# A change to a kernel

A Trainium2 kernel in Tile for eight cores. Each change is traced through the code before it is run; then its result is given, and at the end why.

## The inputs

From the reference program:

~~~python
kernel_name = 'mk_prb_d1_jaxref_r4_87b623'
~~~

The reference program's inputs, by name, type and shape, before any split over the cores:

~~~text
L0_attn_x: bfloat16 [16, 512, 256]
L0_attn_Wq: bfloat16 [256, 256]
L0_attn_bq: bfloat16 [256]
L0_attn_Wk: bfloat16 [256, 256]
L0_attn_bk: bfloat16 [256]
L0_attn_Wv: bfloat16 [256, 256]
L0_attn_bv: bfloat16 [256]
L0_attn_Wo: bfloat16 [256, 256]
L0_attn_bo: bfloat16 [256]
L0_ffn_gate_w: bfloat16 [8, 256]
L0_ffn_beta: bfloat16 [8]
L0_ffn_gate_proj_w: bfloat16 [8, 256, 512]
L0_ffn_up_proj_w: bfloat16 [8, 256, 512]
L0_ffn_down_proj_w: bfloat16 [8, 512, 256]
L0_ffn_shared_gate_w: bfloat16 [1, 256, 512]
L0_ffn_shared_up_w: bfloat16 [1, 256, 512]
L0_ffn_shared_down_w: bfloat16 [1, 512, 256]
~~~

## The kernel

This version passes the check below.

~~~python
import concourse.bass as bass
import concourse.tile as tile
from concourse.ap import dram_disjoint_views
from concourse import mybir
BF = mybir.dt.bfloat16
F32 = mybir.dt.float32
I32 = mybir.dt.int32
AF = mybir.ActivationFunctionType
OP = mybir.AluOpType
AX = mybir.AxisListType
PSUM = bass.MemoryType.PSUM
def input_shard_spec():
    return {"L0_attn_x": (("core_a", "core_b", "hbm"), None, None)}
def kernel(tc, ins, outs):
    nc = tc.nc
    x = ins["L0_attn_x"]
    out = outs[0]
    NT = 8
    with (
        tc.tile_pool(name="const", bufs=1) as cp,
        tc.tile_pool(name="wt", bufs=1) as wp,
        tc.tile_pool(name="act", bufs=1) as ap_,
        tc.tile_pool(name="work", bufs=3) as work,
        tc.tile_pool(name="big", bufs=2) as big,
        tc.tile_pool(name="ps2", bufs=2, space=PSUM) as ps2,
        tc.tile_pool(name="ps1", bufs=4, space=PSUM) as ps1,
    ):
        xs = ap_.tile([128, NT, 256], BF, name="xs")
        xv = x[:, :, :].rearrange("b (j p) d -> p (b j) d", p=128)
        for h in range(4):
            nc.sync.dma_start(out=xs[:, 2 * h:2 * h + 2, :], in_=xv[:, 2 * h:2 * h + 2, :])
        wn = {}
        for n in ("Wq", "Wk", "Wv", "Wo"):
            t = wp.tile([128, 2, 256], BF, name="n" + n)
            nc.sync.dma_start(out=t[:], in_=ins["L0_attn_" + n][:, :].rearrange("(c p) i -> p c i", p=128))
            wn[n] = t
        gwn = cp.tile([8, 256], BF, name="gwn")
        nc.sync.dma_start(out=gwn[:], in_=ins["L0_ffn_gate_w"][:, :])
        bcol = {}
        for n in ("bq", "bk", "bv"):
            t = cp.tile([128, 2], BF, name=n)
            nc.sync.dma_start(out=t[:], in_=ins["L0_attn_" + n][:].rearrange("(c p) -> p c", p=128))
            bcol[n] = t
        bor = cp.tile([1, 256], BF, name="bor")
        nc.sync.dma_start(out=bor[:], in_=ins["L0_attn_bo"][:].rearrange("(o d) -> o d", o=1))
        betab = cp.tile([1, 8], BF, name="betab")
        nc.sync.dma_start(out=betab[:], in_=ins["L0_ffn_beta"][:].rearrange("(o d) -> o d", o=1))
        wall = wp.tile([128, 9, 3072], BF, name="wall")
        for e in [8] + list(range(8)):
            g_ = ins["L0_ffn_shared_gate_w"][0] if e == 8 else ins["L0_ffn_gate_proj_w"][e]
            u_ = ins["L0_ffn_shared_up_w"][0] if e == 8 else ins["L0_ffn_up_proj_w"][e]
            d_ = ins["L0_ffn_shared_down_w"][0] if e == 8 else ins["L0_ffn_down_proj_w"][e]
            nc.sync.dma_start(out=wall[:, e, 0:1024].rearrange("p (k m) -> p k m", k=2), in_=g_.rearrange("(k p) m -> p k m", p=128))
            nc.sync.dma_start(out=wall[:, e, 1024:2048].rearrange("p (k m) -> p k m", k=2), in_=u_.rearrange("(k p) m -> p k m", p=128))
            nc.sync.dma_start(out=wall[:, e, 2048:3072].rearrange("p (k m) -> p k m", k=4), in_=d_.rearrange("(k p) m -> p k m", p=128))
        NSL = 23
        xg = nc.dram_tensor("xg_buf", [NSL * 128, 130], F32)
        yb = nc.dram_tensor("y_buf", [2048, 256], BF)
        zt = cp.tile([128, 130], F32, name="zt")
        nc.vector.memset(zt[:], 0.0)
        nc.vector.memset(zt[:, 129:130].bitcast(I32), 1 << 20)
        nc.scalar.dma_start(out=xg[:, :].rearrange("(i p) f -> p i f", p=128), in_=zt[:].unsqueeze(1).to_broadcast([128, NSL, 130]))
        def scatter(group, **kw):
            i = nc.gpsimd.indirect_dma_start(**kw).ins
            tc.declare_no_dep(i, group=group, reason="scatters of a group write distinct rows")
            tc.add_to_no_dep_group(group, i)
        ident = cp.tile([128, 128], BF, name="ident")
        nc.gpsimd.memset(ident[:], 0.0)
        nc.gpsimd.affine_select(out=ident[:], in_=ident[:], pattern=[[-1, 128]], compare_op=OP.not_equal,
                                fill=1.0, base=0, channel_multiplier=1)
        pidx = cp.tile([128, 1], I32, name="pidx")
        nc.gpsimd.iota(pidx[:], pattern=[[0, 1]], base=0, channel_multiplier=1)
        bit = cp.tile([128, 1], I32, name="bit")
        nc.vector.tensor_single_scalar(out=bit[:], in_=pidx[:], scalar=16, op=OP.bitwise_and)
        bitf = cp.tile([128, 1], F32, name="bitf")
        nc.vector.tensor_copy(out=bitf[:], in_=bit[:])
        msk = cp.tile([128, 2], F32, name="msk")
        nc.vector.tensor_scalar(out=msk[:, 1:2], in0=bitf[:], scalar1=0.25 / 16.0, scalar2=None, op0=OP.mult)
        nc.vector.tensor_scalar(out=msk[:, 0:1], in0=bitf[:], scalar1=-0.25 / 16.0, scalar2=0.25, op0=OP.mult, op1=OP.add)
        bqm = cp.tile([128, 2, 2], F32, name="bqm")
        for c in range(2):
            nc.vector.tensor_scalar(out=bqm[:, c, :], in0=msk[:], scalar1=bcol["bq"][:, c:c + 1], scalar2=None, op0=OP.mult)
        bkf = cp.tile([128, 2], F32, name="bkf")
        nc.vector.tensor_copy(out=bkf[:], in_=bcol["bk"][:])
        tri = cp.tile([128, 128], BF, name="tri")
        nc.gpsimd.memset(tri[:], 1.0)
        nc.gpsimd.affine_select(out=tri[:], in_=tri[:], pattern=[[1, 128]], compare_op=OP.is_gt, fill=0.0, base=0, channel_multiplier=-1)
        io8 = cp.tile([128, 8], I32, name="io8")
        nc.gpsimd.iota(io8[:], pattern=[[1, 8]], base=0, channel_multiplier=0)
        iof = cp.tile([128, 8], F32, name="iof")
        nc.vector.tensor_copy(out=iof[:], in_=io8[:])
        io128 = cp.tile([128, 8], F32, name="io128")
        nc.vector.tensor_scalar(out=io128[:], in0=iof[:], scalar1=128.0, scalar2=None, op0=OP.mult)
        iosl = cp.tile([1, NSL], I32, name="iosl")
        nc.gpsimd.iota(iosl[:], pattern=[[1, NSL]], base=0, channel_multiplier=0)
        ioslf = cp.tile([1, NSL], F32, name="ioslf")
        nc.vector.tensor_copy(out=ioslf[:], in_=iosl[:])
        zrow = cp.tile([1, 128], BF, name="zrow")
        nc.vector.memset(zrow[:], 0.0)
        ones = cp.tile([128, 128], BF, name="ones")
        nc.vector.memset(ones[:], 1.0)
        wT = {}
        for n in ("Wq", "Wk", "Wv", "Wo"):
            ps = ps1.tile([128, 2, 256], BF, name="pst", tag="b1")
            for k in range(2):
                for c in range(2):
                    nc.tensor.transpose(out=ps[:, k, c * 128:(c + 1) * 128], in_=wn[n][:, c, k * 128:(k + 1) * 128], identity=ident[:])
            t = wp.tile([128, 2, 256], BF, name="T" + n)
            nc.vector.tensor_copy(out=t[:], in_=ps[:])
            wT[n] = t
        psg = ps1.tile([128, 2, 8], BF, name="psg", tag="b1")
        for k in range(2):
            nc.tensor.transpose(out=psg[:, k, :], in_=gwn[:, k * 128:(k + 1) * 128], identity=ident[0:8, 0:8])
        gwT = cp.tile([128, 2, 8], BF, name="gwT")
        nc.vector.tensor_copy(out=gwT[:], in_=psg[:])
        mv = cp.tile([128, NT, 2], F32, name="mv")
        rstd = cp.tile([128, NT], F32, name="rstd")
        nmr = cp.tile([128, NT], F32, name="nmr")
        xrow = ap_.tile([128, NT, 2, 130], F32, name="xrow")
        xn = xrow[:, :, 0, 0:128].bitcast(BF)
        nc.gpsimd.iota(xrow[:, :, :, 129].bitcast(I32), pattern=[[256, NT], [1, 2]], base=0, channel_multiplier=2)
        xT = ap_.tile([128, 2, 1024], BF, name="xT")
        xnT = ap_.tile([128, 2, 1024], BF, name="xnT")
        for j in range(NT):
            st = work.tile([128, 6], F32, name="st")
            nc.vector.bn_stats(out=st[:], in_=xs[:, j, :])
            nc.vector.bn_aggr(out=mv[:, j, :], in_=st[:])
        epst = cp.tile([128, 1], F32, name="epst")
        nc.vector.memset(epst[:], 1e-5)
        nc.scalar.activation(out=rstd[:], in_=mv[:, :, 1], func=AF.Sqrt, bias=epst[:], scale=1.0)
        nc.vector.reciprocal(out=rstd[:], in_=rstd[:])
        for j in range(NT):
            nc.vector.tensor_scalar(out=xn[:, j, :], in0=xs[:, j, :], scalar1=mv[:, j, 0:1], scalar2=rstd[:, j:j + 1],
                                    op0=OP.subtract, op1=OP.mult)
            nc.gpsimd.tensor_copy(out=xrow[:, j, 1, 0:128], in_=xrow[:, j, 0, 0:128])
        for (src, dst) in ((xs, xT), (xn, xnT)):
            for hh in range(2):
                ps = ps1.tile([128, 2, 512], BF, name="pst", tag="b1")
                for k in range(2):
                    for jj in range(4):
                        nc.tensor.transpose(out=ps[:, k, jj * 128:(jj + 1) * 128], in_=src[:, hh * 4 + jj, k * 128:(k + 1) * 128], identity=ident[:])
                nc.vector.tensor_copy(out=dst[:, :, hh * 512:(hh + 1) * 512], in_=ps[:])
        gsum = cp.tile([128, 8], F32, name="gsum")
        psl = ps1.tile([128, NT, 8], F32, name="psl", tag="b1")
        pss = ps1.tile([128, 8], F32, name="pss", tag="b1")
        for k in range(2):
            nc.tensor.matmul(pss[:], lhsT=ones[:], rhs=gwT[:, k, :], start=(k == 0), stop=(k == 1))
        nc.vector.tensor_copy(out=gsum[:], in_=pss[:])
        for j in range(NT):
            for k in range(2):
                nc.tensor.matmul(psl[:, j, :], lhsT=xT[:, k, j * 128:(j + 1) * 128], rhs=gwT[:, k, :], start=(k == 0), stop=(k == 1))
        lg = cp.tile([128, NT, 8], F32, name="lg")
        nc.vector.tensor_tensor(out=lg[:], in0=gsum[:].unsqueeze(1).to_broadcast([128, NT, 8]),
                                in1=mv[:, :, 0:1].to_broadcast([128, NT, 8]), op=OP.mult)
        nc.vector.tensor_tensor(out=lg[:], in0=psl[:], in1=lg[:], op=OP.subtract)
        nc.vector.tensor_tensor(out=lg[:], in0=lg[:], in1=rstd[:].unsqueeze(2).to_broadcast([128, NT, 8]), op=OP.mult)
        psb = ps1.tile([128, 8], F32, name="psb", tag="b1")
        nc.tensor.matmul(psb[:], lhsT=ones[0:1, :], rhs=betab[:], start=True, stop=True)
        lb = cp.tile([128, NT, 8], F32, name="lb")
        bbt = cp.tile([128, 8], F32, name="bbt")
        nc.vector.tensor_copy(out=bbt[:], in_=psb[:])
        nc.vector.tensor_tensor(out=lb[:], in0=lg[:], in1=bbt[:].unsqueeze(1).to_broadcast([128, NT, 8]), op=OP.add)
        m8 = cp.tile([128, NT, 8], F32, name="m8")
        ix = cp.tile([128, NT, 8], mybir.dt.uint32, name="ix")
        for j in range(NT):
            nc.vector.max(out=m8[:, j, :], in_=lb[:, j, :])
            nc.vector.max_index(out=ix[:, j, :], in_max=m8[:, j, :], in_values=lb[:, j, :])
        ixf = cp.tile([128, NT, 2], F32, name="ixf")
        nc.vector.tensor_copy(out=ixf[:], in_=ix[:, :, 0:2])
        oh = cp.tile([128, NT, 2, 8], F32, name="oh")
        for k in range(2):
            nc.vector.tensor_tensor(out=oh[:, :, k, :], in0=iof[:].unsqueeze(1).to_broadcast([128, NT, 8]),
                                    in1=ixf[:, :, k:k + 1].to_broadcast([128, NT, 8]), op=OP.is_equal)
        mask = cp.tile([128, NT, 8], BF, name="mask")
        nc.vector.tensor_tensor(out=mask[:], in0=oh[:, :, 0, :], in1=oh[:, :, 1, :], op=OP.add)
        tmp = cp.tile([128, NT, 2, 8], F32, name="tmp")
        for k in range(2):
            nc.vector.tensor_tensor(out=tmp[:, :, k, :], in0=oh[:, :, k, :], in1=lg[:], op=OP.mult)
        lsel = cp.tile([128, NT, 2], F32, name="lsel")
        nc.vector.reduce_sum(out=lsel[:], in_=tmp[:], axis=AX.X)
        nc.scalar.activation(out=lsel[:], in_=lsel[:], func=AF.Tanh, scale=0.5)
        nc.vector.tensor_scalar(out=xrow[:, :, :, 128], in0=lsel[:], scalar1=0.5, scalar2=0.5, op0=OP.mult, op1=OP.add)
        pf = ps1.tile([128, NT, 8], F32, name="pf", tag="b1")
        nc.tensor.matmul(pf[:], lhsT=tri[:], rhs=mask[:], start=True, stop=False)
        for d in range(1, NT):
            nc.tensor.matmul(pf[:, d:NT, :], lhsT=ones[:], rhs=mask[:, 0:NT - d, :], start=False, stop=False, skip_group_check=True)
        nc.tensor.matmul(pf[:], lhsT=zrow[:], rhs=mask[0:1], start=False, stop=True)
        ptot = ps1.tile([128, 8], F32, name="ptot", tag="b1")
        for j in range(NT):
            nc.tensor.matmul(ptot[:], lhsT=ones[:], rhs=mask[:, j, :], start=(j == 0), stop=(j == NT - 1))
        gt = cp.tile([128, 8, 8], F32, name="gt")
        tot = cp.tile([128, 8], F32, name="tot")
        nc.vector.tensor_copy(out=tot[:], in_=ptot[:])
        nc.vector.tensor_tensor(out=gt[:], in0=tot[:].unsqueeze(2).to_broadcast([128, 8, 8]), in1=io128[:].unsqueeze(1).to_broadcast([128, 8, 8]), op=OP.is_gt)
        ntl = cp.tile([128, 8], F32, name="ntl")
        nc.vector.reduce_sum(out=ntl[:], in_=gt[:], axis=AX.X)
        onesf = cp.tile([128, 8], F32, name="onesf")
        nc.vector.memset(onesf[:], 1.0)
        cum = cp.tile([128, 8], F32, name="cum")
        nc.vector.tensor_tensor_scan(out=cum[:], data0=onesf[:], data1=ntl[:], initial=0.0, op0=OP.mult, op1=OP.add)
        base = cp.tile([128, 8], F32, name="base")
        nc.vector.tensor_tensor(out=base[:], in0=cum[:], in1=ntl[:], op=OP.subtract)
        slot = cp.tile([128, NT, 8], F32, name="slot")
        nc.vector.scalar_tensor_tensor(out=slot[:], in0=base[:].unsqueeze(1).to_broadcast([128, NT, 8]), scalar=128.0, in1=pf[:], op0=OP.mult, op1=OP.add)
        for k in range(2):
            nc.vector.tensor_tensor(out=tmp[:, :, k, :], in0=oh[:, :, k, :], in1=slot[:], op=OP.mult)
        posf = cp.tile([128, NT, 2], F32, name="posf")
        nc.vector.reduce_sum(out=posf[:], in_=tmp[:], axis=AX.X)
        posi = cp.tile([128, NT, 2], I32, name="posi")
        nc.vector.tensor_copy(out=posi[:], in_=posf[:])
        ge = cp.tile([1, NSL, 7], F32, name="ge")
        nc.vector.tensor_tensor(out=ge[:], in0=ioslf[:].unsqueeze(2).to_broadcast([1, NSL, 7]), in1=cum[0:1, 0:7].unsqueeze(1).to_broadcast([1, NSL, 7]), op=OP.is_ge)
        eidf = cp.tile([1, NSL], F32, name="eidf")
        nc.vector.reduce_sum(out=eidf[:], in_=ge[:], axis=AX.X)
        eid = cp.tile([1, NSL], I32, name="eid")
        nc.vector.tensor_copy(out=eid[:], in_=eidf[:])
        for j in range(NT):
            for k in range(2):
                scatter("xg", out=xg[:, :], out_offset=bass.IndirectOffsetOnAxis(ap=posi[:, j, k:k + 1].bitcast(mybir.dt.uint32), axis=0),
                                             in_=xrow[:, j, k, :], in_offset=None)
        kT = ap_.tile([128, 2, 1024], BF, name="kT")
        qz = ap_.tile([128, 2, 2, 2, 512], BF, name="qz", tag="qz")
        v1 = ap_.tile([128, NT, 16, 17], BF, name="v1")
        nc.gpsimd.memset(v1[:, :, :, 16:17], 1.0)
        for s in range(2):
            for c in range(2):
                ps = ps1.tile([128, 512], F32, name="psk", tag="b1")
                for k in range(2):
                    nc.tensor.matmul(ps[:], lhsT=wT["Wk"][:, k, c * 128:(c + 1) * 128], rhs=xnT[:, k, s * 512:(s + 1) * 512], start=(k == 0), stop=(k == 1))
                nc.scalar.activation(out=kT[:, c, s * 512:(s + 1) * 512], in_=ps[:], func=AF.Identity, bias=bkf[:, c:c + 1], scale=1.0)
                ps = ps1.tile([128, 512], F32, name="psq", tag="b1")
                for k in range(2):
                    nc.tensor.matmul(ps[:], lhsT=wT["Wq"][:, k, c * 128:(c + 1) * 128], rhs=xnT[:, k, s * 512:(s + 1) * 512], start=(k == 0), stop=(k == 1))
                for par in range(2):
                    nc.vector.tensor_scalar(out=qz[:, c, s, par, :], in0=ps[:], scalar1=msk[:, par:par + 1], scalar2=bqm[:, c, par:par + 1],
                                            op0=OP.mult, op1=OP.add)
        for j in range(NT):
            ps = ps1.tile([128, 256], F32, name="psv", tag="b1")
            for k in range(2):
                nc.tensor.matmul(ps[:], lhsT=xnT[:, k, j * 128:(j + 1) * 128], rhs=wT["Wv"][:, k, :], start=(k == 0), stop=(k == 1))
            nc.scalar.activation(out=v1[:, j, :, 0:16], in_=ps[:].rearrange("p (h d) -> p h d", h=16), func=AF.Copy)
        xb = ap_.tile([128, NT, 256], F32, name="xb")
        bvb = cp.tile([128, 2, 128], BF, name="bvb")
        nc.vector.tensor_copy(out=bvb[:], in_=bcol["bv"][:].unsqueeze(2).to_broadcast([128, 2, 128]))
        for s in range(2):
            psn = ps1.tile([128, 2], F32, name="psn", tag="b1")
            for c in range(2):
                for jj in range(4):
                    nc.tensor.matmul(psn[:, c:c + 1], lhsT=xn[:, s * 4 + jj, c * 128:(c + 1) * 128], rhs=ones[:, 0:1], start=(jj == 0), stop=(jj == 3))
            xsum = work.tile([128, 2], BF, name="xsum")
            nc.vector.tensor_copy(out=xsum[:], in_=psn[:])
            psv = ps1.tile([128, 2], F32, name="psvs", tag="b1")
            for c in range(2):
                for k in range(2):
                    nc.tensor.matmul(psv[:, c:c + 1], lhsT=wT["Wv"][:, k, c * 128:(c + 1) * 128], rhs=xsum[:, k:k + 1], start=(k == 0), stop=(k == 1))
            ev = work.tile([128, 2], F32, name="ev")
            nc.vector.scalar_tensor_tensor(out=ev[:], in0=bcol["bv"][:], scalar=512.0, in1=psv[:], op0=OP.mult, op1=OP.add)
            evb = work.tile([128, 2, 128], BF, name="evb")
            nc.vector.tensor_scalar(out=evb[:], in0=ev[:].unsqueeze(2).to_broadcast([128, 2, 128]), scalar1=1e-9, scalar2=None, op0=OP.mult)
            psx = ps1.tile([128, 256], F32, name="psx", tag="b1")
            nc.tensor.matmul(psx[:], lhsT=ones[0:1, :], rhs=bor[:], start=True, stop=False)
            for k in range(2):
                nc.tensor.matmul(psx[:], lhsT=bvb[:, k, :], rhs=wT["Wo"][:, k, :], start=False, stop=False)
                nc.tensor.matmul(psx[:], lhsT=evb[:, k, :], rhs=wT["Wo"][:, k, :], start=False, stop=(k == 1))
            for jj in range(4):
                nc.vector.tensor_tensor(out=xb[:, s * 4 + jj, :], in0=psx[:], in1=xs[:, s * 4 + jj, :], op=OP.add)
        acc = xb
        for s in range(2):
            for kt in range(4):
                j = s * 4 + kt
                nq = 256 if kt < 3 else 128
                Pp = Pc if kt else None
                Pc = big.tile([128, 2, 4, 2, 256], BF, name="Pc")
                for c in range(2):
                    for bb in range(2):
                        ps = ps2.tile([128, 2, 2, 256], F32, name="pssc", tag="b2")
                        for b2 in range(2):
                            b = bb * 2 + b2
                            nc.tensor.matmul(ps[:, b2, :, 0:nq], lhsT=kT[32 * b:32 * b + 32, c, j * 128:(j + 1) * 128],
                                             rhs=qz[32 * b:32 * b + 32, c, s, :, kt * 128:kt * 128 + nq], start=True, stop=True)
                        Pt = Pc[:, c, 2 * bb:2 * bb + 2, :, 0:nq]
                        nc.scalar.activation(out=Pt, in_=ps[:, :, :, 0:nq], func=AF.Exp)
                        Pd = Pc[:, c, 2 * bb:2 * bb + 2, :, 0:128].rearrange("p a b q -> p (a b) q")
                        nc.gpsimd.affine_select(out=Pd, in_=Pd, pattern=[[0, 4], [1, 128]], compare_op=OP.is_ge, fill=0.0, base=0, channel_multiplier=-1)
                        if kt < 3:
                            Pd = Pc[:, c, 2 * bb:2 * bb + 2, :, 128:256].rearrange("p a b q -> p (a b) q")
                            nc.gpsimd.affine_select(out=Pd, in_=Pd, pattern=[[0, 4], [-1, 128]], compare_op=OP.is_ge, fill=0.0, base=0, channel_multiplier=1)
                psa = ps1.tile([128, 16, 17], F32, name="psa", tag="b1")
                for h in range(16):
                    c, b, par = h // 8, (h % 8) // 2, h % 2
                    if kt > 0:
                        nc.tensor.matmul(psa[:, h, :], lhsT=Pp[:, c, b, par, 128:256], rhs=v1[:, j - 1, h, :], start=True, stop=False)
                    nc.tensor.matmul(psa[:, h, :], lhsT=Pc[:, c, b, par, 0:128], rhs=v1[:, j, h, :], start=(kt == 0), stop=True)
                rl = work.tile([128, 16], F32, name="rl")
                nc.vector.reciprocal(out=rl[:], in_=psa[:, :, 16])
                ctx = work.tile([128, 16, 16], BF, name="ctx")
                nc.vector.tensor_tensor(out=ctx[:], in0=psa[:, :, 0:16], in1=rl[:].unsqueeze(2).to_broadcast([128, 16, 16]), op=OP.mult)
                pst = ps1.tile([128, 2, 128], BF, name="pst", tag="b1")
                cf = ctx[:].rearrange("p h d -> p (h d)")
                for k in range(2):
                    nc.tensor.transpose(out=pst[:, k, :], in_=cf[:, k * 128:(k + 1) * 128], identity=ident[:])
                ctxT = work.tile([128, 2, 128], BF, name="ctxT")
                nc.vector.tensor_copy(out=ctxT[:], in_=pst[:])
                pso = ps1.tile([128, 256], F32, name="pso", tag="b1")
                for k in range(2):
                    nc.tensor.matmul(pso[:], lhsT=ctxT[:, k, :], rhs=wT["Wo"][:, k, :], start=(k == 0), stop=(k == 1))
                nc.vector.tensor_tensor(out=acc[:, j, :], in0=pso[:], in1=xb[:, j, :], op=OP.add)
        for s in range(2):
            hT = big.tile([128, 4, 512], BF, name="hT")
            for m in range(4):
                ps = ps2.tile([128, 2, 512], F32, name="psgu", tag="b2")
                for gi in range(2):
                    for k in range(2):
                        o = gi * 1024 + k * 512 + m * 128
                        nc.tensor.matmul(ps[:, gi, :], lhsT=wall[:, 8, o:o + 128], rhs=xnT[:, k, s * 512:(s + 1) * 512], start=(k == 0), stop=(k == 1))
                sg = work.tile([128, 512], BF, name="sg")
                nc.scalar.activation(out=sg[:], in_=ps[:, 0, :], func=AF.Tanh, scale=0.5)
                t1 = work.tile([128, 512], BF, name="t1")
                nc.vector.scalar_tensor_tensor(out=t1[:], in0=sg[:], scalar=1.0, in1=ps[:, 0, :], op0=OP.add, op1=OP.mult)
                nc.vector.scalar_tensor_tensor(out=hT[:, m, :], in0=t1[:], scalar=0.5, in1=ps[:, 1, :], op0=OP.mult, op1=OP.mult)
            for jj in range(4):
                j = s * 4 + jj
                ps = ps1.tile([128, 256], F32, name="psd", tag="b1")
                for m in range(4):
                    nc.tensor.matmul(ps[:], lhsT=hT[:, m, jj * 128:(jj + 1) * 128], rhs=wall[:, 8, 2048 + m * 256:2048 + (m + 1) * 256], start=(m == 0), stop=(m == 3))
                nc.vector.tensor_tensor(out=acc[:, j, :], in0=ps[:], in1=acc[:, j, :], op=OP.add)
        xgt = ap_.tile([128, NSL, 130], F32, name="xgt")
        xgr = xg[:, :].rearrange("(i p) f -> p i f", p=128)
        for i0 in range(0, NSL, 4):
            i1 = min(NSL, i0 + 4)
            nc.sync.dma_start(out=xgt[:, i0:i1, :], in_=xgr[:, i0:i1, :])
        PE = mybir.EngineType.PE
        _, ev = nc.values_load_multi_w_load_instructions(eid[:], engines=(PE,), min_val=0, max_val=7,
                                                         skip_runtime_bounds_check_because="a count of seven comparisons lies in 0..7")
        for i in range(NSL):
            pst = ps1.tile([128, 2, 128], BF, name="pst", tag="b1")
            xv_ = xgt[:, i, 0:128].bitcast(BF)
            for k in range(2):
                nc.tensor.transpose(out=pst[:, k, :], in_=xv_[:, k * 128:(k + 1) * 128], identity=ident[:])
            xgT = work.tile([128, 2, 128], BF, name="xgT")
            nc.vector.tensor_copy(out=xgT[:], in_=pst[:])
            ps = ps2.tile([128, 2, 4, 128], F32, name="psgu", tag="b2")
            for gi in range(2):
                for m in range(4):
                    for k in range(2):
                        o = gi * 1024 + k * 512 + m * 128
                        nc.tensor.matmul(ps[:, gi, m, :], lhsT=wall[:, bass.ds(ev[i], 1), o:o + 128].rearrange("p o m -> p (o m)"), rhs=xgT[:, k, :], start=(k == 0), stop=(k == 1))
            sg = work.tile([128, 4, 128], BF, name="sg")
            nc.scalar.activation(out=sg[:], in_=ps[:, 0], func=AF.Silu)
            hT = work.tile([128, 4, 128], BF, name="hTr")
            nc.vector.tensor_tensor(out=hT[:], in0=ps[:, 1], in1=sg[:], op=OP.mult)
            pd = ps1.tile([128, 256], F32, name="psd", tag="b1")
            for m in range(4):
                o = 2048 + m * 256
                nc.tensor.matmul(pd[:], lhsT=hT[:, m, :], rhs=wall[:, bass.ds(ev[i], 1), o:o + 256].rearrange("p o m -> p (o m)"), start=(m == 0), stop=(m == 3))
            yt = work.tile([128, 256], BF, name="yt")
            nc.scalar.activation(out=yt[:], in_=pd[:], func=AF.Copy, scale=xgt[:, i, 128:129])
            scatter("yb", out=yb[:, :], out_offset=bass.IndirectOffsetOnAxis(ap=xgt[:, i, 129:130].bitcast(mybir.dt.uint32), axis=0),
                                         in_=yt[:], in_offset=None, bounds_check=2047, oob_is_err=False)
        ysb = ap_.tile([128, NT, 2, 256], BF, name="ysb", tag="qz")
        yr = yb[:, :].rearrange("(j p k) d -> p j k d", p=128, k=2)
        for h in range(2):
            nc.sync.dma_start(out=ysb[:, 4 * h:4 * h + 4], in_=yr[:, 4 * h:4 * h + 4])
        for j in range(NT):
            for k in range(2):
                nc.vector.tensor_tensor(out=acc[:, j, :], in0=acc[:, j, :], in1=ysb[:, j, k, :], op=OP.add)
        outb = ap_.tile([128, NT * 256], BF, name="outb")
        nc.vector.tensor_copy(out=outb[:], in_=acc[:].rearrange("p j d -> p (j d)"))
        every = ap_.tile([128, 8, NT * 256], BF, name="every")
        with tc.collective(replica_groups=[list(range(8))], shared_outs=[every[:]], sems=1) as cc:
            (recv,) = cc.sems
            inc = cc.remote_dma_broadcast_einops(every[:], outb[:], remote_sem=recv, repeat="R p f -> S p R f")
            cc.wait_inc(recv, inc, acquire=[every[:]])
        ov = out[:, :, :].flatten().rearrange("(r j p d) -> r p j d", r=8, j=NT, p=128)
        for r in range(8):
            nc.sync.dma_start(out=ov[r], in_=every[:, r, :].rearrange("p (j d) -> p j d", j=NT))
~~~

## The check

Each version is built for the chip and then run in the instruction-level simulator with its race detector on. The run must end, and the outputs must be finite and agree with the reference within bounds. A version can fail by a data race, a semaphore race, a deadlock, NaN or inf, wrong values, a read of memory that it has not written, or a refusal by the build. The simulator fills memory that was never written with NaN and refuses most reads of bytes that still belong to an earlier tile. Tile gives a tile its slot at its first write; tiles of one tag take their slots in the order in which the code first writes them, while other ready work may be reordered; a deadlock over slots is found when the kernel is built.

## Change 1, to the kernel above

~~~diff
--- before.py
+++ after.py
@@ -2,6 +2,7 @@
 import concourse.tile as tile
 from concourse.ap import dram_disjoint_views
 from concourse import mybir
+from concourse.libnrt import PhysicalAddress, get_dma_mask_from_physical, logical_to_physical_core_id
 BF = mybir.dt.bfloat16
 F32 = mybir.dt.float32
 I32 = mybir.dt.int32
@@ -11,6 +12,17 @@
 PSUM = bass.MemoryType.PSUM
 def input_shard_spec():
     return {"L0_attn_x": (("core_a", "core_b", "hbm"), None, None)}
+def to_core0(tc, cc, sem, every, src, w, stores):
+    for arm in tc.SwitchCoreId([mybir.EngineType.Pool, mybir.EngineType.SP], n=256):
+        r = arm.logical % 8
+        chip = [logical_to_physical_core_id(arm.logical - r + i, arm.node_id_4, trn_type="TRN2") for i in range(8)]
+        masks = [get_dma_mask_from_physical(c, chip[0]) for c in chip]
+        to = PhysicalAddress.from_phys(chip[0])
+        cc.remote_dma(every[:, r, w], src[:, w], remote_sem=sem, pid=to.pnc, routing_id=to.rid, dma_engine_mask=masks[r])
+        if r == 0:
+            cc.wait_inc(sem, sum(bin(m).count("1") for m in masks), acquire=[every[:, :, w]])
+            for dst, rows in stores:
+                tc.nc.sync.dma_start(out=dst, in_=rows)
 def kernel(tc, ins, outs):
     nc = tc.nc
     x = ins["L0_attn_x"]
@@ -365,12 +377,12 @@
             for k in range(2):
                 nc.vector.tensor_tensor(out=acc[:, j, :], in0=acc[:, j, :], in1=ysb[:, j, k, :], op=OP.add)
         outb = ap_.tile([128, NT * 256], BF, name="outb")
-        nc.vector.tensor_copy(out=outb[:], in_=acc[:].rearrange("p j d -> p (j d)"))
         every = ap_.tile([128, 8, NT * 256], BF, name="every")
-        with tc.collective(replica_groups=[list(range(8))], shared_outs=[every[:]], sems=1) as cc:
-            (recv,) = cc.sems
-            inc = cc.remote_dma_broadcast_einops(every[:], outb[:], remote_sem=recv, repeat="R p f -> S p R f")
-            cc.wait_inc(recv, inc, acquire=[every[:]])
-        ov = out[:, :, :].flatten().rearrange("(r j p d) -> r p j d", r=8, j=NT, p=128)
-        for r in range(8):
-            nc.sync.dma_start(out=ov[r], in_=every[:, r, :].rearrange("p (j d) -> p j d", j=NT))
+        ov = out[:, :, :].flatten().rearrange("(r j p d) -> j p r d", r=8, j=NT, p=128)
+        NCH = 4
+        with tc.collective(replica_groups=[list(range(8))], shared_outs=[every[:]], sems=NCH) as cc:
+            for ch in range(NCH):
+                w = slice(ch * 512, ch * 512 + 512)
+                nc.vector.tensor_copy(out=outb[:, w], in_=acc[:, 2 * ch:2 * ch + 2, :].rearrange("p j d -> p (j d)"))
+                to_core0(tc, cc, cc.sems[ch], every, outb, w,
+                         [(ov[j], every[:, :, j * 256:(j + 1) * 256]) for j in (2 * ch, 2 * ch + 1)])
~~~

### Trace

1. The hunks in order.
- The import adds `PhysicalAddress`, `get_dma_mask_from_physical` and `logical_to_physical_core_id`. It touches no memory.
- `to_core0` is new. It makes one arm per core id over Pool and SP, with a remote DMA into `every[:, r, w]`. For `r == 0` it adds a wait on `sem` and two stores on `nc.sync`.
- The single `tensor_copy` into `outb` goes. Four copies of 512 columns replace it.
- `remote_dma_broadcast_einops`, its wait and the eight stores go. There are now four semaphores (`sems=NCH`), one per chunk.
- `ov` changes its layout from `r p j d` to `j p r d`.
- No pool, tag, tile shape or PSUM bank changes, so space needs no sum.

2. Who writes `outb` before it is sent? For `ch=0`, `w` is 0:512 and the source is `acc[:, 0:2, :]`, two tiles of 256, so 512 columns. For `ch=2`, `w` is 1024:1536 and the source is `acc[:, 4:6]`. For `ch=3`, `w` is 1536:2048 and the source is `acc[:, 6:8]`. The four slices cover 0:2048 once. Each copy is fp32 to bf16 on VectorE, SBUF to SBUF, the same cast as before. The adds into `acc[:, j, :]` stand earlier in the text, so the copies depend on them. `remote_dma` reads `src[:, w]` with the same `w` just written, and Tile sees that read-after-write through `outb`. The source is complete.

3. Do the destinations collide? Core r writes `every[:, r, w]`, which starts at column r*2048 + ch*512. Core 0 covers 0:512 in chunk 0, core 3 covers 6144:6656, and core 7 covers 14336:14848. The next chunk is 512 columns further on. Over eight cores and four chunks that makes 32 disjoint regions of 512, which is 16384 columns, exactly the row of `every`. No two senders meet.

4. Could a remote write arrive while core 0's bytes belong to something else? `every` has its own name as tag in `ap_`, with `bufs=1`, and no other tile uses that tag. The only shared tag in that pool is `qz`, used by `qz` and `ysb`. The collective still names `shared_outs=[every[:]]`, the same declaration under which the broadcast wrote into peers. How readiness is signalled lies inside `tc.collective` and is not printed. No earlier holder of those bytes appears in the kernel.

5. What does core 0 read, and behind which wait? For `ch=0` the stores are j=0, reading `every[:, :, 0:256]`, and j=1, reading `every[:, :, 256:512]`. Both lie in `every[:, :, 0:512]`, the slice named by `acquire=[every[:, :, w]]`. For `ch=3`, j is 6 and 7, with columns 1536:1792 and 1792:2048, inside 1536:2048. While core 0 stores chunk 0, a faster core may already be writing chunk 1. Those bytes start at column 512 of each r and are not read by chunk 0's stores. The chunks therefore separate by address, not only by time.

6. Can a wait pass early? Each chunk has its own `cc.sems[ch]`, so chunk 1's increments cannot fill chunk 0's count. The wait asks for the sum of the set bits of all eight `masks`, and core r sends with `masks[r]`. The Trainium skill's DMA page says each participating engine's last descriptor is a strongly ordered increment that lands after that engine's data, and that only the full count means all data landed. Eight senders contribute popcount(`masks[0]`) up to popcount(`masks[7]`), and the target is their total, so no proper subset of arrivals reaches it. This holds if one increment per masked engine is what `remote_dma` posts. Its body is not printed, but the count and the masks come from the same list.

7. Could the cores wait on each other in a cycle? In core 0's arm the send to itself precedes `wait_inc`. In the arms for r = 1 to 7 there is no `wait_inc`, so each of them sends chunk 0, then 1, 2 and 3, without waiting for any chunk to arrive. Core 0's wait for chunk 0 may delay its own chunk 1, but only core 0 needs that chunk. There is no edge back from core 0's stores to another core's send, so the wait graph is acyclic.

8. Which waits went with the removed block? Cores 1 to 7 lose `cc.wait_inc(recv, inc, acquire=[every[:]])`. They also lose all reads of `every`, since the stores stand under `if r == 0`. Nothing on those cores reads unarrived bytes. Their semaphores receive no increments, because every send targets `chip[0]`.

9. Are the stores right in value and shape? `ov[j]` is [128, 8, 256], with element offset r*262144 + j*32768 + p*256 + d. The old `ov[r]` gave the same offset for the same r, j, p, d. `every[:, :, j*256:(j+1)*256]` is [128, 8, 256]. Both sides are bf16 with runs of 256, and partitions come from dim 0. A plain copy on the SP queue is legal.

10. Are the arms consistent? `r = arm.logical % 8`, and `chip` starts at `arm.logical - r`. Logical 0 gives r=0 and 5 gives r=5, both with `chip[0]` made from logical id 0. `to.pnc` and `to.rid` name that core, and the eight arms of one chip name the same receiver. The 256 arms are traced four times, for instructions on Pool and SP only. The stores use SP, which is in the list. Whether the builder accepts `wait_inc` in 32 exclusive arms is not shown, and no printed line forbids it.

11. Is `out` on cores 1 to 7 needed? These cores no longer write it. Before, each core wrote a full copy of the whole result. If every core's copy were compared, seven would be unwritten and hold NaN. The printed text does not say which copies are read. The helper's name and the `r == 0` guard put the whole result in core 0's `out`, and step 9 shows that copy is complete. This stays the main exposure.

12. The riskiest new access is core 0's store from `every[:, :, w]` against the seven remote writers. It is closed by the full-sum wait with `acquire=[every[:, :, w]]` on a semaphore private to the chunk. Addresses, counts and order close in the printed lines, and no fault is certain. The open points are unwritten `out` on the other cores (NaN, should it be read) and builder acceptance of the arms. The forecast is that the version will pass, with moderate confidence.

Verdict before the run: it passes the check (chance of passing: 66 in 100).

### Result

The version passed the check.

## Why change 1 passed

A near version read memory that it had not written, or went out of bounds:

~~~text
concourse.bass_interp.WorkerFailure: Worker process crashed during simulation: 7 (exit code 1)
Worker 7 raised RuntimeError: Attempt to read data for sbuf tensor every_2184 (id: 232) accessed memory that's uninitialized
~~~

From that version to this one:

~~~diff
--- before.py
+++ after.py
@@ -13,6 +13,6 @@
 def input_shard_spec():
     return {"L0_attn_x": (("core_a", "core_b", "hbm"), None, None)}
-def to_core0(tc, cc, sem, every, src, w):
-    for arm in tc.SwitchCoreId([mybir.EngineType.Pool], n=256):
+def to_core0(tc, cc, sem, every, src, w, stores):
+    for arm in tc.SwitchCoreId([mybir.EngineType.Pool, mybir.EngineType.SP], n=256):
         r = arm.logical % 8
         chip = [logical_to_physical_core_id(arm.logical - r + i, arm.node_id_4, trn_type="TRN2") for i in range(8)]
@@ -22,4 +22,6 @@
         if r == 0:
             cc.wait_inc(sem, sum(bin(m).count("1") for m in masks), acquire=[every[:, :, w]])
+            for dst, rows in stores:
+                tc.nc.sync.dma_start(out=dst, in_=rows)
 def kernel(tc, ins, outs):
     nc = tc.nc
@@ -383,5 +385,4 @@
                 w = slice(ch * 512, ch * 512 + 512)
                 nc.vector.tensor_copy(out=outb[:, w], in_=acc[:, 2 * ch:2 * ch + 2, :].rearrange("p j d -> p (j d)"))
-                to_core0(tc, cc, cc.sems[ch], every, outb, w)
-                for j in (2 * ch, 2 * ch + 1):
-                    nc.sync.dma_start(out=ov[j], in_=every[:, :, j * 256:(j + 1) * 256])
+                to_core0(tc, cc, cc.sems[ch], every, outb, w,
+                         [(ov[j], every[:, :, j * 256:(j + 1) * 256]) for j in (2 * ch, 2 * ch + 1)])
~~~

The easiest place to break was the reading of `every` on cores 1 to 7. After the change every send goes to `chip[0]`, so those cores' `every` is never written. The line that keeps it right is `if r == 0:` around both `cc.wait_inc(...)` and the loop `for dst, rows in stores:`. Only core 0 then reads `every`.

The near version shows what this prevents. There `if r == 0` held only the wait, and the stores `nc.sync.dma_start(out=ov[j], in_=every[:, :, j * 256:(j + 1) * 256])` stood after `to_core0`, so all eight cores ran them. Worker 7 stopped at a read of `every_2184` that is "uninitialized": nothing had written those bytes there.

On core 0 the stores are ordered by `acquire=[every[:, :, w]]`. The declaration itself holds no engine. Later reads of that slice wait for the count, and a dependent inside the arm waits for that arm's count. Stores j = 2·ch and 2·ch+1 read exactly columns ch·512 to ch·512+512. Adding SP to the arm's engine list lets the stores issue there. That a read of unwritten bytes stops the run is what the message reports.

The trace in hindsight. Steps 8 and 5 decided it: no reader of `every` remains on cores 1 to 7, and core 0's reads lie inside the acquired slice. Two steps hold a false sentence. Step 7 says "Core 0's wait for chunk 0 may delay its own chunk 1"; by default `wait_inc` executes nothing and holds no engine, so in the arm only the stores wait for the count. The absence of a cycle stands. Step 8 says of cores 1 to 7 that "Their semaphores receive no increments"; no remote increment reaches them, but the join of the arms pads a core whose arm announced less up to the largest count, and the end of the kernel waits for that count. Step 8's point about the reads of `every` stands. Step 6's one increment per mask bit and step 4's readiness signal rested on unprinted code; the pass settles them for the simulator. It also settles step 10's doubt about building the arms and step 11's about the unwritten `out` on cores 1 to 7. The recount agrees: 8·4 = 32 regions of 512, 16384 columns, and offsets r·262144 + j·32768 + p·256 + d.

To carry over. When a broadcast to all cores becomes a send to one, check that every read of the receiving buffer moves under the same core test as its wait, since on the other cores those bytes are never written.
